# A change to a kernel

A Trainium2 kernel in raw Bass. Each change is traced through the code before it is run; then its result is given, and at the end why.

## The inputs

From the reference program:

~~~python
kernel_name = 'mk_lm_tower_d1_tok_ids768_r4_87e100'
~~~

The reference program's inputs, by name, type and shape:

~~~text
x: int32 [8, 1024]
mask_BS_i2_0: int32 [8, 1024]
L0_tok_token_table: float32 [8000, 192]
L0_tok_segm_table: float32 [3, 192]
L0_attn_qkv_weight: float32 [576, 192]
L0_attn_proj_weight: float32 [192, 192]
L0_ffn_w1: float32 [768, 192]
L0_ffn_b1: float32 [768]
L0_ffn_alpha_w1: float32 [768]
L0_ffn_alpha_a1: float32 [192]
L0_ffn_w2: float32 [192, 768]
L0_ffn_b2: float32 [192]
L0_ffn_alpha_w2: float32 [192]
L0_ffn_alpha_a2: float32 [768]
~~~

## The kernel

This version passes the check below. Parts that the changes do not touch are left out, as marked.

~~~python
from contextlib import ExitStack
import concourse.bass as bass
from concourse import mybir
F32 = mybir.dt.float32
F16 = mybir.dt.float16
BF16 = mybir.dt.bfloat16
I32 = mybir.dt.int32
ALU = mybir.AluOpType
ACT = mybir.ActivationFunctionType
X = mybir.AxisListType.X
P = 128
B, SEQ = 8, 1024
C = 192
H, D = 12, 16
HID = 768
TB = SEQ // P
TH = TB // 2
NQ = TH * P
HALVES = 2 * B
KC = C // 2
HB = HID // P
WB = 3 * C // KC
GH = 4
HG = H // GH
VE = D + 1
VW = H * VE + 2 * D - VE
GROUPS = 2 * H
UNITS = HG * TB
EPS = 1e-5
QN, QP = -8.0, 7.0
GELU_CLIP = 10.0
ROUND = 1.5 * 2.0 ** 23
MAGIC = float(0x5F3759DF)
QK_SCALE = 64.0
SCORE_SCALE = D ** -0.5 / QK_SCALE ** 2
ORDER = ("Y0 Y1 P0 Y2 Y3 A0 F0 A1 F1 A2 F2 A3 F3 B0 C0 B1 C1 r0 B2 C2 r1 B3 r2 C3 r3 R0 G0 G1 n0 G2 G3 n1 "
         "H0 H1 D0 H2 H3 L0 E0 D1 E1 n2 D2 E2 I0 I1 n3 D3 I2 I3 E3 X0 X1 X2 X3 X4 X5")
WORK = [(w[0], int(w[1])) for w in ORDER.split()]
JOBS = [w for w in WORK if w[0] in "ABCDEFGHIXY"]
BANKS = 3
X_UNIT = 21
LAG = {**dict.fromkeys("ABCDE", 2), **dict.fromkeys("FGHIX", -1), "Y": -2}
PER_HALF = {**dict.fromkeys("ABCDEFGHIY", TH), "X": HB}
EVACS = {"B": 2, "E": 2}
def job_half(kind, s):
    return s + LAG[kind]
def job_runs(kind, s0):
    return 0 <= job_half(kind, s0) < HALVES
def unit_work():
    units = [[] for _ in range(UNITS)]
    n = 0
    for kind, t in WORK:
        if kind == "X":
            units[X_UNIT].append((kind, t))
            continue
        units[max(n - 1, 0) // 2 if kind in "rRnLP" else n // 2].append((kind, t))
        n += kind not in "rRnLP"
    assert n <= 2 * X_UNIT
    return units
UNIT_WORK = unit_work()
def slots(u):
    work = UNIT_WORK[u]
    if u == X_UNIT:
        return work[:BANKS], work[BANKS:]
    first = [i for i, w in enumerate(work) if w in JOBS]
    cut = first[1] if len(first) > 1 else len(work)
    return work[:cut], work[cut:]
def bank_of(job):
    return JOBS.index(job) % BANKS
def job_before(job, s0):
    at = JOBS.index(job)
    for back in (0, 1):
        for other in reversed(JOBS[:at] if back == 0 else JOBS):
            if bank_of(other) == bank_of(job) and job_runs(other[0], s0 - back):
                return other, back
    return None
def layer(nc, x_tok, x_seg, tok_table, seg_table, w_qkv, w_proj, w1, b1, aw1, aa1, w2, b2, aw2, aa2,
          pos, out):
    ctx = ExitStack()
    with ctx:
        def sb(name, shape, dt=F32):
            return ctx.enter_context(nc.sbuf_tensor(name, shape, dt))
        def sem(name):
            return ctx.enter_context(nc.semaphore(name))
        h_all = sb("h_all", [P, B * TB * C])
        probs = sb("probs", [P, 2, GH, NQ])
        qT = sb("qT", [P, 2, H // 2, SEQ], F16)
        kA = sb("kA", [P, 2, H // 2, SEQ], F16)
        kB = sb("kB", [P, 2, H // 2, SEQ], F16)
        v_sb = sb("v_sb", [P, 2, TB, VW])
        hn = sb("hn", [P, TH, C])
        hT = sb("hT", [KC, TH, 2, P])
        stack = sb("stack", [P, 2, 2, H, 4, D], F16)
        o_sb = sb("o_sb", [P, HG, NQ])
        xq = sb("xq", [P, TH, C], BF16)
        xqT = sb("xqT", [KC, 2, NQ], BF16)
        gelu = sb("gelu", [P, HB, NQ])
        hq = sb("hq", [P, HB, NQ], BF16)
        o_nat, oT = hn, hT
        gelu_f = gelu[:].rearrange("p j n -> p (j n)")
        xf = gelu_f[:, 0:TH * C].rearrange("p (t c) -> p t c", c=C)
        qkn = gelu_f[:, 0:2 * C]
        y_sb = gelu_f[:, TH * C:2 * TH * C].rearrange("p (t c) -> p t c", c=C)
        sq = gelu_f[:, 2 * TH * C:4 * TH * C].rearrange("p (t c) -> p t c", c=2 * C)
        qk = hq[:].rearrange("p j n -> p (j n)").bitcast(F32).rearrange("p (t c) -> p t c", c=2 * C)
        st = sb("st", [P, TH, 6])
        mv = sb("mv", [P, TH, 2])
        va, ra, wa = sb("va", [P, TH]), sb("ra", [P, TH]), sb("wa", [P, TH])
        vq, rq, wq_ = (sb(n, [P, TH, GROUPS]) for n in ("vq", "rq", "wq_"))
        rsum = sb("rsum", [P, H])
        gate_sb = sb("gate_sb", [P, 1])
        wT = sb("wT", [KC, 2, 3 * C])
        wmean = sb("wmean", [KC, 2, GROUPS])
        wpT = sb("wpT", [KC, 2, C])
        w1T = sb("w1T", [KC, 2, HID], BF16)
        w2T = sb("w2T", [P, HB, C], BF16)
        a1, ia1, a2, ia2 = (sb(n, [P, 1]) for n in ("a1", "ia1", "a2", "ia2"))
# ... lines 118 to 135 left out
        w1_q = hq_f[:, 0:HB * C].rearrange("p (j c) -> p j c", c=C)
        w2_q = hq_f[0:KC, HB * C:HB * C + 2 * HID].rearrange("p (r h) -> p r h", h=HID)
        ps_s = ctx.enter_context(nc.psum_tensor("ps_s", [P, GH, NQ], F32))
        ps_o = ctx.enter_context(nc.psum_tensor("ps_o", [P, NQ], F32))
        ps_j = ctx.enter_context(nc.psum_tensor("ps_j", [P, BANKS, 512], F32))
        idx_loaded, w_loaded, aw_loaded = sem("idx_loaded"), sem("w_loaded"), sem("aw_loaded")
        pos_loaded, seg_added, tok_added = sem("pos_loaded"), sem("seg_added"), sem("tok_added")
        idx_ready, ident_ready, filled = sem("idx_ready"), sem("ident_ready"), sem("filled")
        pool_step, dve_step = sem("pool_step"), sem("dve_step")
        weights_q, weights_mm, weights_ready = sem("weights_q"), sem("weights_mm"), sem("weights_ready")
        hn_ready, stack_ready, xq_ready, hq_ready = (
            sem(n) for n in ("hn_ready", "stack_ready", "xq_ready", "hq_ready"))
        scores_mm, exp_done, heads_mm, heads_out = (
            sem(n) for n in ("scores_mm", "exp_done", "heads_mm", "heads_out"))
        out_ready, stored = sem("out_ready"), sem("stored")
        job_mm = {k: sem(f"{k}_mm") for k in PER_HALF}
        job_out = {k: sem(f"{k}_out") for k in PER_HALF}
        def nth(half, t, per):
            return half * per + (t + 1)
        def out_count(job, half):
            kind, t = job
            return (half * PER_HALF[kind] + (t + 1)) * EVACS.get(kind, 1)
        def h_tile(half, t):
            return h_all[:, bass.ds(half * (TH * C) + t * C, C)]
        def bank(job):
            return ps_j[:, bank_of(job), :]
        def bank16(job, dt):
            return ps_j[:, bank_of(job), :].bitcast(dt)
        def attends(s0):
            return 0 <= s0 < HALVES
        def halfsteps(eng, one):
            for s in range(-2, 2):
                one(s, s, s // 2)
            with eng.Fori(0, (B - 2) // 2) as turn:
                for k in range(4):
                    one(2 + k, turn * 4 + (2 + k), turn * 2 + (1 + k // 2))
            for s in range(HALVES - 2, HALVES + 2):
                one(s, s, s // 2)
        block = ctx.enter_context(nc.Block())
        @block.sync
        def _(sp):
            sp.dma_start(idx_in[:, 0], x_tok.rearrange("b (p j) -> p b j", j=TB)).then_inc(idx_loaded, 16)
            sp.dma_start(idx_in[:, 1], x_seg.rearrange("b (p j) -> p b j", j=TB)).then_inc(idx_loaded, 16)
            pos_v = pos.rearrange("(p j) c -> p (j c)", j=TB)
            def load_pos(b):
                sp.dma_start(h_all[:, b * TB * C:(b + 1) * TB * C], pos_v).then_inc(pos_loaded, 16)
                sp.wait_ge(pos_loaded, 16 * (b + 1))
            load_pos(0)
            sp.dma_start(wq_nat, w_qkv.rearrange("(r p) c -> p r c", p=KC)).then_inc(w_loaded, 16)
            sp.dma_start(wp_nat, w_proj.rearrange("(r p) c -> p r c", p=KC)).then_inc(w_loaded, 16)
            sp.dma_start(w1_nat, w1.rearrange("(p j) c -> p j c", j=HB)).then_inc(w_loaded, 16)
            sp.dma_start(w2_nat, w2.rearrange("(p r) h -> p r h", r=2)).then_inc(w_loaded, 16)
            for b in range(1, B):
                load_pos(b)
            def one(s0, s, b):
                if not job_runs("Y", s0):
                    return
                y = job_half("Y", s)
                sp.wait_ge(out_ready, nth(y, 0, 1))
                sp.dma_start(out_rows[:, bass.ds(b - 1, 1), s0 % 2 * TH * C:(s0 % 2 + 1) * TH * C],
                             h_all[:, bass.ds(y * (TH * C), TH * C)]).then_inc(stored, 16)
            out_rows = out.rearrange("b (p j) c -> p b (j c)", j=TB)
            halfsteps(sp, one)
            sp.wait_ge(stored, 16 * HALVES)
        @block.gpsimd
        def _(pool):
            def gather(table, which, b, done):
                for j in range(TB):
                    t = b * TB + j
                    nc.gpsimd.indirect_dma_start(
                        out=h_all[:, t * C:(t + 1) * C], out_offset=None, in_=table,
                        in_offset=bass.IndirectOffsetOnAxis(ap=idx[:, which, t:t + 1], axis=0),
                        compute_op=ALU.add).then_inc(done, 16)
            for m in (ident, ident_h, ident_b):
                nc.gpsimd.memset(m[:], 0.0).then_inc(pool_step, 1)
            for n, m in enumerate((ident, ident_h, ident_b)):
                pool.wait_ge(pool_step, n + 1)
                nc.gpsimd.affine_select(out=m[:], in_=m[:], compare_op=ALU.not_equal, fill=1.0, base=0,
                                        pattern=[[-1, P]], channel_multiplier=1).then_inc(ident_ready, 1)
            pool.wait_ge(idx_ready, 1)
            for b in range(B):
                pool.wait_ge(pos_loaded, 16 * (b + 1))
                gather(seg_table, 1, b, seg_added)
                pool.wait_ge(seg_added, 16 * TB * (b + 1))
                if b:
                    pool.wait_ge(tok_added, 16 * TB * b)
                gather(tok_table, 0, b, tok_added)
                if b < 2:
                    if b == 0:
                        pool.wait_ge(ident_ready, 3)
                    else:
                        pool.wait_ge(filled, 3 * b)
                    nc.gpsimd.memset(kA[P // 2:P, b].bitcast(F32), 0.0).then_inc(filled, 1)
                    pool.wait_ge(filled, 3 * b + 1)
                    nc.gpsimd.memset(kB[0:P // 2, b].bitcast(F32), 0.0).then_inc(filled, 1)
                    pool.wait_ge(filled, 3 * b + 2)
                    nc.gpsimd.memset(v_sb[:, b], 1.0).then_inc(filled, 1)
            def one(s0, s, b):
                if not job_runs("Y", s0):
                    return
                y = job_half("Y", s)
                pool.wait_ge(job_out["Y"], nth(y, TH - 1, TH))
                nc.gpsimd.tensor_tensor(y_sb, y_sb, b2_row[:].unsqueeze(1).broadcast_to([P, TH, C]),
                                        ALU.add).then_inc(pool_step, 1)
                pool.wait_ge(pool_step, y + 4)
                hv = h_all[:, bass.ds(y * (TH * C), TH * C)]
                nc.gpsimd.tensor_tensor(hv, hv, gelu_f[:, TH * C:2 * TH * C],
                                        ALU.add).then_inc(out_ready, 1)
            halfsteps(pool, one)
        @block.scalar
        def _(act):
            act.dma_start(aa1_in, aa1.unsqueeze(0).broadcast_to([P, C])).then_inc(aw_loaded, 16)
            act.dma_start(aa2_in, aa2.unsqueeze(0).broadcast_to([P, HID])).then_inc(aw_loaded, 16)
            act.dma_start(aw1_sb[:], aw1.rearrange("(p j) -> p j", j=HB)).then_inc(aw_loaded, 16)
            act.dma_start(b1_sb[:], b1.rearrange("(p j) -> p j", j=HB)).then_inc(aw_loaded, 16)
            act.dma_start(aw2c[:], aw2.rearrange("(p r) -> p r", r=2)).then_inc(aw_loaded, 16)
            act.dma_start(s2_row[:], aw2.unsqueeze(0).broadcast_to([P, C])).then_inc(aw_loaded, 16)
            act.dma_start(b2_row[:], b2.unsqueeze(0).broadcast_to([P, C])).then_inc(aw_loaded, 16)
            act.wait_ge(weights_ready, 1)
            def qk_out(s0, s, t):
                half = job_half("B", s)
                act.wait_ge(job_mm["B"], nth(half, t, TH))
                if job_half("B", s0) >= 1:
                    act.wait_ge(stack_ready, nth(half - 1, t, TH))
                if t == 0 and job_runs("X", s0 - 1):
                    act.wait_ge(hq_ready, nth(job_half("X", s - 1), HB - 1, HB))
                src = bank(("B", t))[:, 0:2 * C]
                nc.scalar.activation(qk[:, t], src, ACT.Copy).then_inc(job_out["B"], 1)
                nc.scalar.activation(sq[:, t], src, ACT.Square).then_inc(job_out["B"], 1)
            def v_out(s0, s, t):
                p0 = job_half("C", s0)
                act.wait_ge(job_mm["C"], nth(job_half("C", s), t, TH))
                nc.scalar.activation(v_sb[:, p0 // 2 % 2, p0 % 2 * TH + t, 0:H * VE].rearrange("p (h e) -> p h e", e=VE)[:, :, 0:D],
                                     bank(("C", t))[:, 0:C].rearrange("p (h d) -> p h d", d=D),
                                     ACT.Copy).then_inc(job_out["C"], 1)
            def gelu_out(s0, s, j):
                half = job_half("X", s)
                act.wait_ge(job_mm["X"], nth(half, j, HB))
                if j == 0 and job_runs("Y", s0):
                    act.wait_ge(out_ready, nth(job_half("Y", s), 0, 1))
                nc.scalar.activation(gelu[:, j], bank(("X", j)), ACT.Gelu, bias=b1_sb[:, j:j + 1],
                                     scale=s1_sb[:, j:j + 1]).then_inc(job_out["X"], 1)
            def exps(s0, s, u, pair):
                act.wait_ge(scores_mm, 2 * UNITS * s + (2 * u + pair + 1))
                nc.scalar.activation(probs[:, u % 2, 2 * pair:2 * pair + 2], ps_s[:, 2 * pair:2 * pair + 2],
                                     ACT.Exp, scale=SCORE_SCALE).then_inc(exp_done, 1)
            def one(s0, s, b):
                for u in range(UNITS):
                    work = slots(u)
                    if u == X_UNIT and job_runs("X", s0):
                        for j in range(HB):
                            gelu_out(s0, s, j)
                    for pair in range(2):
                        if attends(s0):
                            exps(s0, s, u, pair)
                        for kind, t in work[pair]:
                            if kind == "B" and job_runs("B", s0):
                                qk_out(s0, s, t)
                            if kind == "C" and job_runs("C", s0):
                                v_out(s0, s, t)
            halfsteps(act, one)
        @block.vector
        def _(dve):
            steps = {"done": 0, "turns": 0}
            def link(ins):
                steps["done"] += 1
                ins.then_inc(dve_step, 1)
                dve.wait_ge(dve_step, steps["turns"] + steps["done"])
            ts = nc.vector.tensor_scalar
            tt = nc.vector.tensor_tensor
            stt = nc.vector.scalar_tensor_tensor
            def rsqrt(y, v, w):
                link(ts(w.bitcast(I32), v.bitcast(I32), 1, None, ALU.logical_shift_right))
                link(ts(y.bitcast(I32), w.bitcast(I32), -1.0, MAGIC, ALU.mult, ALU.add))
                for _ in range(3):
                    link(stt(out=w, in0=y, scalar=-0.5, in1=y, op0=ALU.mult, op1=ALU.mult))
                    link(tt(w, w, v, ALU.mult))
                    link(stt(out=y, in0=w, scalar=1.5, in1=y, op0=ALU.add, op1=ALU.mult))
            def gate():
                nc.vector.memset(gate_sb[:], 0.0)
            def norm_stats(half):
                gate()
                for t in range(TH):
                    last = nc.vector.bn_stats(st[:, t], h_tile(half, t))
                link(last)
                gate()
                for t in range(TH):
                    last = nc.vector.bn_aggr(mv[:, t], st[:, t])
                link(last)
                link(ts(va[:], mv[:, :, 1], EPS, None, ALU.add))
                rsqrt(ra[:], va[:], wa[:])
            def first_norm(p0, p):
                if not 0 <= p0 < HALVES:
                    return
                b = p0 // 2
                dve.wait_ge(tok_added, (p - p0 % 2 + 2) * (TB * 8))
                norm_stats(p)
                if p0:
                    dve.wait_ge(job_mm["A"], nth(p - 1, TH - 1, TH))
                for t in range(TH):
                    ts(hn[:, t], h_tile(p, t), mv[:, t, 0:1], ra[:, t:t + 1],
                       ALU.subtract, ALU.mult).then_inc(hn_ready, 1)
            def quantise(dst, src, tmp, lo, hi):
                link(ts(tmp, src, lo, hi, ALU.max, ALU.min))
                return ts(dst, tmp, ROUND, -ROUND, ALU.add, ALU.add)
            def copy_out(job, half, dst, src):
                dve.wait_ge(job_mm[job[0]], nth(half, job[1], PER_HALF[job[0]]))
                nc.vector.tensor_copy(dst, src).then_inc(job_out[job[0]], 1)
            def squares_sum(s0, s, t):
                half = job_half("B", s)
                dve.wait_ge(job_out["B"], out_count(("B", t), half))
                link(nc.vector.tensor_reduce(vq[:, t], sq[:, t].rearrange("p (g d) -> p g d", d=D), X, ALU.add))
            def qk_rsqrt():
                link(ts(vq[:], vq[:], 1.0 / (D * QK_SCALE ** 2), EPS / QK_SCALE ** 2, ALU.mult, ALU.add))
                rsqrt(rq[:], vq[:], wq_[:])
            def split_qk(s0, s, t):
                half, h0 = job_half("D", s), job_half("D", s0)
                g = lambda a: a.rearrange("p (g d) -> p g d", d=D)
                if TH * h0 + t:
                    dve.wait_ge(stack_ready, half * TH + t)
                if job_runs("I", s0) and WORK.index(("n", t)) > WORK.index(("L", 0)):
                    dve.wait_ge(xq_ready, nth(job_half("I", s), 0, 1))
                link(tt(g(qkn), g(qk[:, t]), rq[:, t].unsqueeze(2).broadcast_to([P, GROUPS, D]), ALU.mult))
                if TH * h0 + t >= 2:
                    dve.wait_ge(job_mm["E"], half * TH + (t - 1))
                for n, (hi, lo) in enumerate((((0, 2, 1), (2, 4, 1)), ((0, 4, 2), (1, 4, 2)))):
                    src = qkn[:, n * C:(n + 1) * C].rearrange("p (h d) -> p h d", d=D)
                    src = src.unsqueeze(2).broadcast_to([P, H, 2, D])
                    part = stack[:, t % 2, n]
                    high = part[:, :, hi[0]:hi[1]:hi[2], :]
                    nc.vector.tensor_copy(high, src).then_inc(dve_step, 1)
                    steps["done"] += 1
                dve.wait_ge(dve_step, steps["turns"] + steps["done"])
                for n, (hi, lo) in enumerate((((0, 2, 1), (2, 4, 1)), ((0, 4, 2), (1, 4, 2)))):
                    src = qkn[:, n * C:(n + 1) * C].rearrange("p (h d) -> p h d", d=D)
                    src = src.unsqueeze(2).broadcast_to([P, H, 2, D])
                    part = stack[:, t % 2, n]
                    high = part[:, :, hi[0]:hi[1]:hi[2], :]
                    last = tt(part[:, :, lo[0]:lo[1]:lo[2], :], src, high, ALU.subtract)
                last.then_inc(stack_ready, 1)
            def head_outputs(s0, s, group):
                dve.wait_ge(heads_mm, UNITS * s + TB * (group + 1))
                nc.vector.tensor_copy(o_sb[:, group], ps_o[:]).then_inc(heads_out, 1)
            def second_norm(s0, s):
                half = job_half("I", s)
                norm_stats(half)
                link(ts(ra[:], ra[:], ia1[:], None, ALU.mult))
                for t in range(TH):
                    last = ts(xf[:, t], h_tile(half, t), mv[:, t, 0:1], ra[:, t:t + 1],
                              ALU.subtract, ALU.mult)
                link(last)
                quantise(xq[:], xf, xf, QN, QP).then_inc(xq_ready, 1)
            def job_result(s0, s, kind, t):
                if not job_runs(kind, s0):
                    return
                half, h0 = job_half(kind, s), job_half(kind, s0)
                job = (kind, t)
                ps = bank(job)
                tile = h0 % 2 * TH + t
                par = h0 // 2 % 2
                if kind == "A":
                    copy_out(job, half, hT[:, t], ps[0:KC, 0:2 * P].rearrange("p (k n) -> p k n", k=2))
                if kind == "D":
                    copy_out(job, half, qT[:, par, :, tile * P:(tile + 1) * P],
                             bank16(job, F16)[:, 0:HB * P].rearrange("p (i n) -> p i n", n=P))
                if kind == "E":
                    for lo, dst in ((0, kA), (P // 2, kB)):
                        copy_out(job, half, dst[lo:lo + P // 2, par, :, tile * P:(tile + 1) * P],
                                 bank16(job, F16)[lo:lo + P // 2, 0:HB * P].rearrange("p (i n) -> p i n", n=P))
                if kind == "F":
                    dve.wait_ge(job_mm["F"], nth(half, t, TH))
                    heads = ps[:, 0:H * 2 * D].rearrange("p (h e) -> p h e", e=2 * D)
                    if h0 or t:
                        dve.wait_ge(job_out["F"], half * TH + t)
                    link(nc.vector.reciprocal(rsum[:], heads[:, :, D]))
                    tt(o_nat[:, t].rearrange("p (h d) -> p h d", d=D), heads[:, :, 0:D],
                       rsum[:].unsqueeze(2).broadcast_to([P, H, D]), ALU.mult).then_inc(job_out["F"], 1)
                if kind == "G":
                    copy_out(job, half, oT[:, t], ps[0:KC, 0:2 * P].rearrange("p (k n) -> p k n", k=2))
                if kind == "H":
                    dve.wait_ge(job_mm["H"], nth(half, t, TH))
                    tt(h_tile(half, t), ps[:, 0:C], h_tile(half, t), ALU.add).then_inc(job_out["H"], 1)
                    if t == TH - 1:
                        dve.wait_ge(job_out["H"], nth(half, t, TH))
                if kind == "I":
                    copy_out(job, half, xqT[:, :, t * P:(t + 1) * P],
# ... lines 422 to 432 left out
            def start():
                dve.wait_ge(idx_loaded, 32)
                for w, rows in ((0, tok_table.shape[0]), (1, seg_table.shape[0])):
                    link(ts(idx_f[:, w], idx_in[:, w], 0.0, float(rows), ALU.is_lt, ALU.mult))
                    link(tt(idx_f[:, w], idx_f[:, w], idx_in[:, w], ALU.add))
                    last = ts(idx[:, w], idx_f[:, w].rearrange("p b j -> p (b j)"), 0.0, float(rows - 1),
                              ALU.max, ALU.min)
                last.then_inc(idx_ready, 1)
                dve.wait_ge(aw_loaded, 16 * 7)
                for a, ia, src, n in ((a1, ia1, aa1_in, C), (a2, ia2, aa2_in, HID)):
                    link(nc.vector.tensor_reduce(a[:], src, X, ALU.add))
                    link(ts(a[:], a[:], 1.0 / n, None, ALU.mult))
                    link(nc.vector.reciprocal(ia[:], a[:]))
                link(ts(bound[:], ia2[:], -GELU_CLIP, None, ALU.mult))
                link(stt(out=bound[:], in0=ia2[:], scalar=GELU_CLIP, in1=bound[:], op0=ALU.mult, op1=ALU.max))
                link(ts(qhi[:], bound[:], QP, None, ALU.min))
                link(ts(qlo[:], bound[:], -1.0, QN, ALU.mult, ALU.max))
                link(ts(s1_sb[:], aw1_sb[:], a1[:], None, ALU.mult))
                link(ts(s2_row[:], s2_row[:], a2[:], None, ALU.mult))
                link(nc.vector.reciprocal(iaw1[:], aw1_sb[:]))
                link(nc.vector.reciprocal(iaw2[:], aw2c[:]))
                dve.wait_ge(w_loaded, 16 * 4)
                for nat, q, ia, n in ((w1_nat, w1_q, iaw1, HB), (w2_nat, w2_q, iaw2, 2)):
                    for j in range(n):
                        last = ts(nat[:, j], nat[:, j], ia[:, j:j + 1], None, ALU.mult)
                    link(last)
                    quantise(q, nat, nat, QN, QP).then_inc(weights_q, 1)
                dve.wait_ge(weights_mm, 1)
                for k in range(2):
                    last = nc.vector.tensor_copy(wT[:, k, 0:2 * C], ps_j[0:KC, k, 0:2 * C])
                last = nc.vector.tensor_copy(wT[:, :, 2 * C:3 * C],
                                             ps_j[0:KC, 2, 0:2 * C].rearrange("p (k c) -> p k c", k=2))
                link(last)
                nc.vector.tensor_copy(wpT[:], ps_o[0:KC, 0:2 * C].rearrange("p (k c) -> p k c", k=2))
                for k in range(2):
                    g = wT[:, k, 0:2 * C].rearrange("p (g d) -> p g d", d=D)
                    link(nc.vector.tensor_reduce(wmean[:, k], g, X, ALU.add))
                    link(ts(wmean[:, k], wmean[:, k], -1.0 / D, None, ALU.mult))
                    link(tt(g, g, wmean[:, k].unsqueeze(2).broadcast_to([KC, GROUPS, D]), ALU.add))
                dve.wait_ge(weights_mm, 2)
                for k in range(2):
                    nc.vector.tensor_copy(w1T[:, k], ps_s[0:KC, k].bitcast(BF16)[:, 0:HID])
                for lo, n in ((0, 4), (4, 2)):
                    for j in range(n):
                        last = nc.vector.tensor_copy(
                            w2T[:, lo + j].rearrange("p (c r) -> p c r", r=2),
                            ps_s[:, 2 + lo // 4].bitcast(BF16)[:, j * C:(j + 1) * C].rearrange("p (r c) -> p c r", r=2))
                link(last)
                dve.wait_ge(filled, 6)
                nc.vector.tensor_copy(a1[:], a1[:]).then_inc(weights_ready, 1)
            def one(s0, s):
                for u in range(UNITS):
                    for n, work in enumerate(slots(u)):
                        if n == 1 and u % TB == 0:
                            if u == 0 and attends(s0 - 1):
                                head_outputs(s0 - 1, s - 1, HG - 1)
                            elif u and attends(s0):
                                head_outputs(s0, s, u // TB - 1)
                        for kind, t in work:
                            if kind == "r" and job_runs("B", s0):
                                squares_sum(s0, s, t)
                            elif kind == "R" and job_runs("B", s0):
                                qk_rsqrt()
                            elif kind == "n" and job_runs("D", s0):
                                split_qk(s0, s, t)
                            elif kind == "L" and job_runs("I", s0):
                                second_norm(s0, s)
                            elif kind == "P":
                                first_norm(s0 + 2, s + 2)
                            elif kind in job_out:
                                job_result(s0, s, kind, t)
            start()
# ... lines 505 to 516 left out
        def _(pe):
            mm = nc.tensor.matmul
            def start():
                pe.wait_ge(ident_ready, 3)
                pe.wait_ge(w_loaded, 16 * 4)
                for k in range(2):
                    cols = slice(k * KC, (k + 1) * KC)
                    for r in range(4):
                        nc.tensor.transpose(ps_j[0:KC, k, r * KC:(r + 1) * KC], wq_nat[:, r, cols], ident[0:KC, 0:KC])
                    for r in range(2):
                        nc.tensor.transpose(ps_j[0:KC, 2, k * C + r * KC:k * C + (r + 1) * KC],
                                            wq_nat[:, 4 + r, cols], ident[0:KC, 0:KC])
                    for r in range(2):
                        last = nc.tensor.transpose(ps_o[0:KC, k * C + r * KC:k * C + (r + 1) * KC],
                                                   wp_nat[:, r, cols], ident[0:KC, 0:KC])
                last.then_inc(weights_mm, 1)
                pe.wait_ge(weights_q, 2)
                for k in range(2):
                    for j in range(HB):
                        nc.tensor.transpose(ps_s[0:KC, k].bitcast(BF16)[:, j * P:(j + 1) * P],
                                            w1_q[:, j, k * KC:(k + 1) * KC], ident_b[:])
                for j in range(HB):
                    for r in range(2):
                        at = j % 4 * C + r * KC
                        last = nc.tensor.transpose(ps_s[:, 2 + j // 4].bitcast(BF16)[:, at:at + KC],
                                                   w2_q[:, r, j::HB], ident_b[0:KC, 0:KC])
                last.then_inc(weights_mm, 1)
                pe.wait_ge(weights_ready, 1)
            def scores(s0, s, u):
                par, nh = s0 // 2 % 2, s0 % 2
                group, m = divmod(u, TB)
                if u == 0 and nh == 0:
                    pe.wait_ge(job_out["D"], (s + 2) * TH)
                    pe.wait_ge(job_out["E"], (s + 2) * TH * 2)
                for j in range(GH):
                    if j % 2 == 0 and (u or attends(s0 - 1)):
                        pe.wait_ge(exp_done, 2 * UNITS * s + (2 * u - 1 + j // 2))
                    head = GH * group + j
                    k = kA if head % 2 == 0 else kB
# ... lines 556 to 559 left out
            def heads(s0, s, u):
                par = s0 // 2 % 2
                group, m = divmod(u, TB)
                if u == 0 and s0 % 2 == 0:
                    pe.wait_ge(job_out["C"], (s + 2) * TH)
                if m == 0 and (group or attends(s0 - 1)):
                    pe.wait_ge(heads_out, HG * s + group)
                pe.wait_ge(exp_done, 2 * UNITS * s + (2 * u + 2))
                for j in range(GH):
                    last = mm(ps_o[32 * j:32 * j + 2 * D, :], v_sb[:, par, m, (GH * group + j) * VE:(GH * group + j) * VE + 2 * D],
                              probs[:, u % 2, j], start=(m == 0), stop=(m == TB - 1))
                last.then_inc(heads_mm, 1)
            def job(s0, s, kind, t):
                if not job_runs(kind, s0):
                    return
                half, h0 = job_half(kind, s), job_half(kind, s0)
                prior = job_before((kind, t), s0)
                if prior:
                    (pk, pt), back = prior
                    pe.wait_ge(job_out[pk], out_count((pk, pt), job_half(pk, s - back)))
                ps = bank((kind, t))
                if kind == "A":
                    pe.wait_ge(hn_ready, nth(half, t, TH))
                    for k in range(2):
                        last = nc.tensor.transpose(ps[0:KC, k * P:(k + 1) * P], hn[:, t, k * KC:(k + 1) * KC], ident[:])
                if kind == "B":
                    pe.wait_ge(job_out["A"], nth(half, t, TH))
                if kind in "BC":
                    lo, hi = (0, 2 * C) if kind == "B" else (2 * C, 3 * C)
                    for k in range(2):
                        last = mm(ps[:, 0:hi - lo], hT[:, t, k], wT[:, k, lo:hi], start=(k == 0), stop=(k == 1))
                if kind in "DE":
                    pe.wait_ge(stack_ready, nth(half, t, TH))
                    for i in range(H // 2):
                        src = stack[:, t % 2, "DE".index(kind), 2 * i:2 * i + 2].rearrange("p h a d -> p (h a d)")
                        last = nc.tensor.transpose(bank16((kind, t), F16)[:, i * P:(i + 1) * P], src, ident_h[:])
                if kind == "F":
                    if t == 0:
                        pe.wait_ge(heads_out, nth(half, HG - 1, HG))
                    for g in range(HG):
                        last = nc.tensor.transpose(ps[:, g * P:(g + 1) * P], o_sb[:, g, t * P:(t + 1) * P], ident[:])
                if kind == "G":
                    pe.wait_ge(job_out["F"], nth(half, t, TH))
                    for k in range(2):
                        last = nc.tensor.transpose(ps[0:KC, k * P:(k + 1) * P], o_nat[:, t, k * KC:(k + 1) * KC], ident[:])
                if kind == "H":
                    pe.wait_ge(job_out["G"], nth(half, t, TH))
                    for k in range(2):
                        last = mm(ps[:, 0:C], oT[:, t, k], wpT[:, k], start=(k == 0), stop=(k == 1))
                if kind == "I":
                    if t == 0:
                        pe.wait_ge(xq_ready, nth(half, 0, 1))
                    for k in range(2):
                        last = nc.tensor.transpose(bank16((kind, t), BF16)[0:KC, k * P:(k + 1) * P],
                                                   xq[:, t, k * KC:(k + 1) * KC], ident_b[:])
                if kind == "X":
                    if t == 0:
                        pe.wait_ge(job_out["I"], nth(half, TH - 1, TH))
                    for k in range(2):
                        last = mm(ps, w1T[:, k, t * P:(t + 1) * P], xqT[:, k], start=(k == 0), stop=(k == 1))
                if kind == "Y":
                    if t == 0:
                        pe.wait_ge(hq_ready, nth(half, HB - 1, HB))
                    for j in range(HB):
                        last = mm(ps[:, 0:C], hq[:, j, t * P:(t + 1) * P], w2T[:, j], start=(j == 0), stop=(j == HB - 1))
                last.then_inc(job_mm[kind], 1)
            def one(s0, s, b):
                for u in range(UNITS):
                    first, second = slots(u)
                    if u == X_UNIT:
                        for kind, t in first:
                            job(s0, s, kind, t)
                        first = []
                    if attends(s0):
                        scores(s0, s, u)
                    for kind, t in first:
                        if kind in job_mm:
                            job(s0, s, kind, t)
                    if u and attends(s0):
                        heads(s0, s, u - 1)
                    elif not u and attends(s0 - 1):
                        heads(s0 - 1, s - 1, UNITS - 1)
                    for kind, t in second:
                        if kind in job_mm:
                            job(s0, s, kind, t)
            start()
            halfsteps(pe, one)
LINKS_PER_TURN = 4 * 75
_INS = ['x', 'mask_BS_i2_0', 'L0_tok_token_table', 'L0_tok_segm_table', 'L0_attn_qkv_weight',
        'L0_attn_proj_weight', 'L0_ffn_w1', 'L0_ffn_b1', 'L0_ffn_alpha_w1', 'L0_ffn_alpha_a1',
        'L0_ffn_w2', 'L0_ffn_b2', 'L0_ffn_alpha_w2', 'L0_ffn_alpha_a2']
def positions():
    import numpy as np
    at = np.arange(SEQ, dtype=np.float32)[:, None]
    ids = np.arange(C, dtype=np.float32)[None, :]
    even_exp = np.floor(ids / np.float32(2.0)) * np.float32(2.0) / np.float32(C)
    angle = at / np.power(np.float32(10000.0), even_exp)
    return np.where(np.arange(C) % 2 == 0, np.sin(angle), np.cos(angle)).astype(np.float32)
def kernel(**inputs):
# ... lines 659 to 663 left out
    for name, a in [(n, inputs[n]) for n in _INS] + [("positions", positions())]:
        a = np.ascontiguousarray(a)
        arrays[f"in_{name}"] = a
        args.append(nc.dram_tensor(f"in_{name}", a.shape, mybir.dt.from_np(a.dtype), kind="ExternalInput").ap())
    out = nc.dram_tensor("out", (B, SEQ, C), F32, kind="ExternalOutput").ap()
# ... lines 669 to 672 left out
~~~

## The check

Each version is built for the chip and then run in the instruction-level simulator with its race detector on. The run must end, and the outputs must be finite and agree with the reference within bounds. A version can fail by a data race, a semaphore race, a deadlock, NaN or inf, wrong values, a read of memory that it has not written, or a refusal by the build. The simulator fills memory that was never written with NaN and refuses most reads of bytes that still belong to an earlier tile.

## Change 1, to the kernel above

~~~diff
--- before.py
+++ after.py
@@ -33,12 +33,36 @@
 MAGIC = float(0x5F3759DF)
 QK_SCALE = 64.0
 SCORE_SCALE = D ** -0.5 / QK_SCALE ** 2
-ORDER = ("Y0 Y1 P0 Y2 Y3 A0 F0 A1 F1 A2 F2 A3 F3 B0 C0 B1 C1 r0 B2 C2 r1 B3 r2 C3 r3 R0 G0 G1 n0 G2 G3 n1 "
-         "H0 H1 D0 H2 H3 L0 E0 D1 E1 n2 D2 E2 I0 I1 n3 D3 I2 I3 E3 X0 X1 X2 X3 X4 X5")
-WORK = [(w[0], int(w[1])) for w in ORDER.split()]
-JOBS = [w for w in WORK if w[0] in "ABCDEFGHIXY"]
+PLAN = """
+Y0 ; Y1
+Y2 ; Y3 P0
+F0 ; F1
+F2 ;
+F3 A0 ; A1 A2
+A3 B0 ; C0 G0
+B1 C1 ; G1 r0
+B2 ; C2 G2 r1
+B3 ; C3 G3 r2
+H0 ;
+H1 ; H2 r3
+H3 ; l0 R0
+; n0
+D0 ; E0 n1 m0
+D1 ; E1
+n2 I0 ; I1
+D2 ; E2 n3
+I2 ; I3
+X0 X1 X2 ; X3 X4 X5
+D3 ; E3
+"""
+JOB_KINDS = "ABCDEFGHIXY"
+UNIT_WORK = [[[(w[0], int(w[1])) for w in half.split()] for half in line.split(";")]
+             for line in PLAN.strip().split("\n")]
+UNIT_WORK += [[[], []]] * (UNITS - len(UNIT_WORK))
+WORK = [w for unit in UNIT_WORK for part in unit for w in part]
+JOBS = [w for w in WORK if w[0] in JOB_KINDS]
 BANKS = 3
-X_UNIT = 21
+X_UNIT = next(u for u, unit in enumerate(UNIT_WORK) if ("X", 0) in unit[0])
 LAG = {**dict.fromkeys("ABCDE", 2), **dict.fromkeys("FGHIX", -1), "Y": -2}
 PER_HALF = {**dict.fromkeys("ABCDEFGHIY", TH), "X": HB}
 EVACS = {"B": 2, "E": 2}
@@ -46,25 +70,6 @@
     return s + LAG[kind]
 def job_runs(kind, s0):
     return 0 <= job_half(kind, s0) < HALVES
-def unit_work():
-    units = [[] for _ in range(UNITS)]
-    n = 0
-    for kind, t in WORK:
-        if kind == "X":
-            units[X_UNIT].append((kind, t))
-            continue
-        units[max(n - 1, 0) // 2 if kind in "rRnLP" else n // 2].append((kind, t))
-        n += kind not in "rRnLP"
-    assert n <= 2 * X_UNIT
-    return units
-UNIT_WORK = unit_work()
-def slots(u):
-    work = UNIT_WORK[u]
-    if u == X_UNIT:
-        return work[:BANKS], work[BANKS:]
-    first = [i for i, w in enumerate(work) if w in JOBS]
-    cut = first[1] if len(first) > 1 else len(work)
-    return work[:cut], work[cut:]
 def bank_of(job):
     return JOBS.index(job) % BANKS
 def job_before(job, s0):
@@ -88,7 +93,7 @@
         kA = sb("kA", [P, 2, H // 2, SEQ], F16)
         kB = sb("kB", [P, 2, H // 2, SEQ], F16)
         v_sb = sb("v_sb", [P, 2, TB, VW])
-        hn = sb("hn", [P, TH, C])
+        o_nat = sb("o_nat", [P, TH, C])
         hT = sb("hT", [KC, TH, 2, P])
         stack = sb("stack", [P, 2, 2, H, 4, D], F16)
         o_sb = sb("o_sb", [P, HG, NQ])
@@ -96,8 +101,9 @@
         xqT = sb("xqT", [KC, 2, NQ], BF16)
         gelu = sb("gelu", [P, HB, NQ])
         hq = sb("hq", [P, HB, NQ], BF16)
-        o_nat, oT = hn, hT
+        oT = hT
         gelu_f = gelu[:].rearrange("p j n -> p (j n)")
+        hn = gelu_f[:, 0:TH * C].rearrange("p (t c) -> p t c", c=C)
         xf = gelu_f[:, 0:TH * C].rearrange("p (t c) -> p t c", c=C)
         qkn = gelu_f[:, 0:2 * C]
         y_sb = gelu_f[:, TH * C:2 * TH * C].rearrange("p (t c) -> p t c", c=C)
@@ -106,7 +112,8 @@
         st = sb("st", [P, TH, 6])
         mv = sb("mv", [P, TH, 2])
         va, ra, wa = sb("va", [P, TH]), sb("ra", [P, TH]), sb("wa", [P, TH])
-        vq, rq, wq_ = (sb(n, [P, TH, GROUPS]) for n in ("vq", "rq", "wq_"))
+        st2, mv2, ra2 = sb("st2", [P, TH, 6]), sb("mv2", [P, TH, 2]), sb("ra2", [P, TH])
+        vq, rq, wq_ = (sb(n, [P, TH, GROUPS + 1]) for n in ("vq", "rq", "wq_"))
         rsum = sb("rsum", [P, H])
         gate_sb = sb("gate_sb", [P, 1])
         wT = sb("wT", [KC, 2, 3 * C])
@@ -139,7 +146,8 @@
         ps_o = ctx.enter_context(nc.psum_tensor("ps_o", [P, NQ], F32))
         ps_j = ctx.enter_context(nc.psum_tensor("ps_j", [P, BANKS, 512], F32))
         idx_loaded, w_loaded, aw_loaded = sem("idx_loaded"), sem("w_loaded"), sem("aw_loaded")
-        pos_loaded, seg_added, tok_added = sem("pos_loaded"), sem("seg_added"), sem("tok_added")
+        pos_loaded = sem("pos_loaded")
+        seg_added, tok_added = ([sem(f"{n}{i}") for i in range(2)] for n in ("seg_added", "tok_added"))
         idx_ready, ident_ready, filled = sem("idx_ready"), sem("ident_ready"), sem("filled")
         pool_step, dve_step = sem("pool_step"), sem("dve_step")
         weights_q, weights_mm, weights_ready = sem("weights_q"), sem("weights_mm"), sem("weights_ready")
@@ -199,9 +207,9 @@
             sp.wait_ge(stored, 16 * HALVES)
         @block.gpsimd
         def _(pool):
-            def gather(table, which, b, done):
-                for j in range(TB):
-                    t = b * TB + j
+            def gather(table, which, half, done):
+                for j in range(TH):
+                    t = half * TH + j
                     nc.gpsimd.indirect_dma_start(
                         out=h_all[:, t * C:(t + 1) * C], out_offset=None, in_=table,
                         in_offset=bass.IndirectOffsetOnAxis(ap=idx[:, which, t:t + 1], axis=0),
@@ -212,24 +220,29 @@
                 pool.wait_ge(pool_step, n + 1)
                 nc.gpsimd.affine_select(out=m[:], in_=m[:], compare_op=ALU.not_equal, fill=1.0, base=0,
                                         pattern=[[-1, P]], channel_multiplier=1).then_inc(ident_ready, 1)
+            def fill(n, dst, value):
+                if n == 0:
+                    pool.wait_ge(ident_ready, 3)
+                else:
+                    pool.wait_ge(filled, n)
+                nc.gpsimd.memset(dst, value).then_inc(filled, 1)
+            def constant_parts(b):
+                fill(3 * b, kA[P // 2:P, b].bitcast(F32), 0.0)
+                fill(3 * b + 1, kB[0:P // 2, b].bitcast(F32), 0.0)
+                fill(3 * b + 2, v_sb[:, b], 1.0)
             pool.wait_ge(idx_ready, 1)
-            for b in range(B):
-                pool.wait_ge(pos_loaded, 16 * (b + 1))
-                gather(seg_table, 1, b, seg_added)
-                pool.wait_ge(seg_added, 16 * TB * (b + 1))
-                if b:
-                    pool.wait_ge(tok_added, 16 * TB * b)
-                gather(tok_table, 0, b, tok_added)
-                if b < 2:
-                    if b == 0:
-                        pool.wait_ge(ident_ready, 3)
-                    else:
-                        pool.wait_ge(filled, 3 * b)
-                    nc.gpsimd.memset(kA[P // 2:P, b].bitcast(F32), 0.0).then_inc(filled, 1)
-                    pool.wait_ge(filled, 3 * b + 1)
-                    nc.gpsimd.memset(kB[0:P // 2, b].bitcast(F32), 0.0).then_inc(filled, 1)
-                    pool.wait_ge(filled, 3 * b + 2)
-                    nc.gpsimd.memset(v_sb[:, b], 1.0).then_inc(filled, 1)
+            for half in range(HALVES + 1):
+                if half < HALVES:
+                    pool.wait_ge(pos_loaded, 16 * (half // 2 + 1))
+                    gather(seg_table, 1, half, seg_added[half % 2])
+                    if half < 2:
+                        constant_parts(half)
+                if half:
+                    prior = half - 1
+                    pool.wait_ge(seg_added[prior % 2], 16 * TH * (prior // 2 + 1))
+                    if prior >= 2:
+                        pool.wait_ge(tok_added[prior % 2], 16 * TH * (prior // 2))
+                    gather(tok_table, 0, prior, tok_added[prior % 2])
             def one(s0, s, b):
                 if not job_runs("Y", s0):
                     return
@@ -264,10 +277,19 @@
                 nc.scalar.activation(sq[:, t], src, ACT.Square).then_inc(job_out["B"], 1)
             def v_out(s0, s, t):
                 p0 = job_half("C", s0)
+                if t == 0 and p0 in (0, 2):
+                    act.wait_ge(filled, 3 * (p0 // 2 + 1))
                 act.wait_ge(job_mm["C"], nth(job_half("C", s), t, TH))
                 nc.scalar.activation(v_sb[:, p0 // 2 % 2, p0 % 2 * TH + t, 0:H * VE].rearrange("p (h e) -> p h e", e=VE)[:, :, 0:D],
                                      bank(("C", t))[:, 0:C].rearrange("p (h d) -> p h d", d=D),
                                      ACT.Copy).then_inc(job_out["C"], 1)
+            def q_out(s0, s, t):
+                p0 = job_half("D", s0)
+                tile = p0 % 2 * TH + t
+                act.wait_ge(job_mm["D"], nth(job_half("D", s), t, TH))
+                nc.scalar.activation(qT[:, p0 // 2 % 2, :, tile * P:(tile + 1) * P],
+                                     bank16(("D", t), F16)[:, 0:H // 2 * P].rearrange("p (i n) -> p i n", n=P),
+                                     ACT.Copy).then_inc(job_out["D"], 1)
             def gelu_out(s0, s, j):
                 half = job_half("X", s)
                 act.wait_ge(job_mm["X"], nth(half, j, HB))
@@ -281,7 +303,7 @@
                                      ACT.Exp, scale=SCORE_SCALE).then_inc(exp_done, 1)
             def one(s0, s, b):
                 for u in range(UNITS):
-                    work = slots(u)
+                    work = UNIT_WORK[u]
                     if u == X_UNIT and job_runs("X", s0):
                         for j in range(HB):
                             gelu_out(s0, s, j)
@@ -293,6 +315,8 @@
                                 qk_out(s0, s, t)
                             if kind == "C" and job_runs("C", s0):
                                 v_out(s0, s, t)
+                            if kind == "D" and job_runs("D", s0):
+                                q_out(s0, s, t)
             halfsteps(act, one)
         @block.vector
         def _(dve):
@@ -313,7 +337,7 @@
                     link(stt(out=y, in0=w, scalar=1.5, in1=y, op0=ALU.add, op1=ALU.mult))
             def gate():
                 nc.vector.memset(gate_sb[:], 0.0)
-            def norm_stats(half):
+            def norm_stats(half, st, mv):
                 gate()
                 for t in range(TH):
                     last = nc.vector.bn_stats(st[:, t], h_tile(half, t))
@@ -322,16 +346,17 @@
                 for t in range(TH):
                     last = nc.vector.bn_aggr(mv[:, t], st[:, t])
                 link(last)
-                link(ts(va[:], mv[:, :, 1], EPS, None, ALU.add))
-                rsqrt(ra[:], va[:], wa[:])
             def first_norm(p0, p):
                 if not 0 <= p0 < HALVES:
                     return
-                b = p0 // 2
-                dve.wait_ge(tok_added, (p - p0 % 2 + 2) * (TB * 8))
-                norm_stats(p)
+                dve.wait_ge(tok_added[p0 % 2], (p - p0 % 2 + 2) * (TH * 8))
+                norm_stats(p, st, mv)
+                link(ts(va[:], mv[:, :, 1], EPS, None, ALU.add))
+                rsqrt(ra[:], va[:], wa[:])
                 if p0:
                     dve.wait_ge(job_mm["A"], nth(p - 1, TH - 1, TH))
+                if job_runs("X", p0 - 3):
+                    dve.wait_ge(hq_ready, nth(job_half("X", p - 3), HB - 1, HB))
                 for t in range(TH):
                     ts(hn[:, t], h_tile(p, t), mv[:, t, 0:1], ra[:, t:t + 1],
                        ALU.subtract, ALU.mult).then_inc(hn_ready, 1)
@@ -344,18 +369,26 @@
             def squares_sum(s0, s, t):
                 half = job_half("B", s)
                 dve.wait_ge(job_out["B"], out_count(("B", t), half))
-                link(nc.vector.tensor_reduce(vq[:, t], sq[:, t].rearrange("p (g d) -> p g d", d=D), X, ALU.add))
-            def qk_rsqrt():
-                link(ts(vq[:], vq[:], 1.0 / (D * QK_SCALE ** 2), EPS / QK_SCALE ** 2, ALU.mult, ALU.add))
-                rsqrt(rq[:], vq[:], wq_[:])
+                link(nc.vector.tensor_reduce(vq[:, t, 0:GROUPS], sq[:, t].rearrange("p (g d) -> p g d", d=D), X, ALU.add))
+            def second_stats(s0, s):
+                norm_stats(job_half("H", s), st2, mv2)
+                link(ts(vq[:, :, GROUPS], mv2[:, :, 1], EPS, None, ALU.add))
+            def roots(s0):
+                if job_runs("B", s0):
+                    v = vq[:, :, 0:GROUPS]
+                    link(ts(v, v, 1.0 / (D * QK_SCALE ** 2), EPS / QK_SCALE ** 2, ALU.mult, ALU.add))
+                lo = 0 if job_runs("B", s0) else GROUPS
+                hi = GROUPS + 1 if job_runs("H", s0) else GROUPS
+                if lo < hi:
+                    rsqrt(rq[:, :, lo:hi], vq[:, :, lo:hi], wq_[:, :, lo:hi])
             def split_qk(s0, s, t):
                 half, h0 = job_half("D", s), job_half("D", s0)
                 g = lambda a: a.rearrange("p (g d) -> p g d", d=D)
                 if TH * h0 + t:
                     dve.wait_ge(stack_ready, half * TH + t)
-                if job_runs("I", s0) and WORK.index(("n", t)) > WORK.index(("L", 0)):
+                if job_runs("I", s0) and WORK.index(("n", t)) > WORK.index(("m", 0)):
                     dve.wait_ge(xq_ready, nth(job_half("I", s), 0, 1))
-                link(tt(g(qkn), g(qk[:, t]), rq[:, t].unsqueeze(2).broadcast_to([P, GROUPS, D]), ALU.mult))
+                link(tt(g(qkn), g(qk[:, t]), rq[:, t, 0:GROUPS].unsqueeze(2).broadcast_to([P, GROUPS, D]), ALU.mult))
                 if TH * h0 + t >= 2:
                     dve.wait_ge(job_mm["E"], half * TH + (t - 1))
                 for n, (hi, lo) in enumerate((((0, 2, 1), (2, 4, 1)), ((0, 4, 2), (1, 4, 2)))):
@@ -378,10 +411,9 @@
                 nc.vector.tensor_copy(o_sb[:, group], ps_o[:]).then_inc(heads_out, 1)
             def second_norm(s0, s):
                 half = job_half("I", s)
-                norm_stats(half)
-                link(ts(ra[:], ra[:], ia1[:], None, ALU.mult))
+                link(ts(ra2[:], rq[:, :, GROUPS], ia1[:], None, ALU.mult))
                 for t in range(TH):
-                    last = ts(xf[:, t], h_tile(half, t), mv[:, t, 0:1], ra[:, t:t + 1],
+                    last = ts(xf[:, t], h_tile(half, t), mv2[:, t, 0:1], ra2[:, t:t + 1],
                               ALU.subtract, ALU.mult)
                 link(last)
                 quantise(xq[:], xf, xf, QN, QP).then_inc(xq_ready, 1)
@@ -395,9 +427,6 @@
                 par = h0 // 2 % 2
                 if kind == "A":
                     copy_out(job, half, hT[:, t], ps[0:KC, 0:2 * P].rearrange("p (k n) -> p k n", k=2))
-                if kind == "D":
-                    copy_out(job, half, qT[:, par, :, tile * P:(tile + 1) * P],
-                             bank16(job, F16)[:, 0:HB * P].rearrange("p (i n) -> p i n", n=P))
                 if kind == "E":
                     for lo, dst in ((0, kA), (P // 2, kB)):
                         copy_out(job, half, dst[lo:lo + P // 2, par, :, tile * P:(tile + 1) * P],
@@ -478,11 +507,10 @@
                             w2T[:, lo + j].rearrange("p (c r) -> p c r", r=2),
                             ps_s[:, 2 + lo // 4].bitcast(BF16)[:, j * C:(j + 1) * C].rearrange("p (r c) -> p c r", r=2))
                 link(last)
-                dve.wait_ge(filled, 6)
                 nc.vector.tensor_copy(a1[:], a1[:]).then_inc(weights_ready, 1)
             def one(s0, s):
                 for u in range(UNITS):
-                    for n, work in enumerate(slots(u)):
+                    for n, work in enumerate(UNIT_WORK[u]):
                         if n == 1 and u % TB == 0:
                             if u == 0 and attends(s0 - 1):
                                 head_outputs(s0 - 1, s - 1, HG - 1)
@@ -491,11 +519,13 @@
                         for kind, t in work:
                             if kind == "r" and job_runs("B", s0):
                                 squares_sum(s0, s, t)
-                            elif kind == "R" and job_runs("B", s0):
-                                qk_rsqrt()
+                            elif kind == "l" and job_runs("H", s0):
+                                second_stats(s0, s)
+                            elif kind == "R":
+                                roots(s0)
                             elif kind == "n" and job_runs("D", s0):
                                 split_qk(s0, s, t)
-                            elif kind == "L" and job_runs("I", s0):
+                            elif kind == "m" and job_runs("I", s0):
                                 second_norm(s0, s)
                             elif kind == "P":
                                 first_norm(s0 + 2, s + 2)
@@ -546,6 +576,8 @@
                 par, nh = s0 // 2 % 2, s0 % 2
                 group, m = divmod(u, TB)
                 if u == 0 and nh == 0:
+                    if s0 <= 2:
+                        pe.wait_ge(filled, 3 * (s0 // 2 + 1))
                     pe.wait_ge(job_out["D"], (s + 2) * TH)
                     pe.wait_ge(job_out["E"], (s + 2) * TH * 2)
                 for j in range(GH):
@@ -625,7 +657,7 @@
                 last.then_inc(job_mm[kind], 1)
             def one(s0, s, b):
                 for u in range(UNITS):
-                    first, second = slots(u)
+                    first, second = UNIT_WORK[u]
                     if u == X_UNIT:
                         for kind, t in first:
                             job(s0, s, kind, t)
@@ -644,7 +676,7 @@
                             job(s0, s, kind, t)
             start()
             halfsteps(pe, one)
-LINKS_PER_TURN = 4 * 75
+LINKS_PER_TURN = 4 * 64
 _INS = ['x', 'mask_BS_i2_0', 'L0_tok_token_table', 'L0_tok_segm_table', 'L0_attn_qkv_weight',
         'L0_attn_proj_weight', 'L0_ffn_w1', 'L0_ffn_b1', 'L0_ffn_alpha_w1', 'L0_ffn_alpha_a1',
         'L0_ffn_w2', 'L0_ffn_b2', 'L0_ffn_alpha_w2', 'L0_ffn_alpha_a2']
~~~

### Trace

1. The hunks, in diff order.
 - `PLAN` replaces `ORDER`, `unit_work` and `slots`; `JOBS`, `bank_of` and `X_UNIT` follow from it.
 - `o_nat` becomes its own buffer. `hn` becomes `gelu_f[:, 0:TH*C]`, the bytes of `xf` and `qkn`.
 - New `st2`, `mv2`, `ra2`; `vq`, `rq`, `wq_` gain a 25th column.
 - `seg_added` and `tok_added` become pairs. Gathers run per half, with fills among them.
 - `v_out` and `scores` wait on `filled`; the wait before `weights_ready` goes.
 - D is evacuated by ScalarE in `q_out`.
 - `norm_stats` loses its root. `second_stats`, `roots` and `m` replace `R` and `L`.
 - `LINKS_PER_TURN` becomes 4*64.

2. Plan indices. The lines give 20 units, X at unit 18 and D3/E3 at 19. JOBS: Y 0-3, F 4-7, A 8-11, B0 12, C0 13, G0 14, B1 15, C1 16, G1 17, B2 18, C2 19, G2 20, B3 21, C3 22, G3 23, H 24-27, D0 28, E0 29, D1 30, E1 31, I0 32, I1 33, D2 34, E2 35, I2 36, I3 37, X 38-43, D3 44, E3 45. There are 46 jobs. Banks follow `% 3`. At wrap, Y0 waits for E3 (bank 0), Y1 for X5 (bank 1) and Y2 for D3 (bank 2). In the last step, s0=17, D and E did not run at 16, so `job_before` picks X4, X5 and X3. Every reuse waits on the last occupant's `job_out`.

3. Does the link constant hold? Per half-step: first_norm 2+1+11=14, r 4, l 3, R 1+11=12, n 4*3=12, m 1+1+1=3, F 4. That is 52. The old code: 14+4+12+12+17+4=63 out of 75, so the omitted branches hold 12. 52+12=64, which matches.

4. `hn` over gelu, at the write. P0 in step s writes half s+2 into floats 0..767. The gelu data there was read by the previous step's hq quantisation; `if job_runs("X", p0 - 3)` waits `hq_ready` for X half s-2, the half processed in step s-1. At s0=2: p0=4, p0-3=1, half 0 runs. At s0=1: p0-3=0, half -1, no wait and no X yet. The previous n3 read of `qkn` is earlier on VectorE, and the linked stats between it and `hn` wait on later instructions of that FIFO queue. PE's previous `hn` reads are covered by `job_mm["A"]`.

5. `hn` until it is consumed. PE reads it at A0..A3 (units 4-5). The next writers are n0 (`qkn`, unit 12), m0 (`xf`, unit 13) and gelu (unit 18). VectorE passes the A3 `copy_out`, which waits A_mm, before n0. `y_sb` is 768..1535 and `sq` 1536..3071, both disjoint from `hn`. Closed.

6. Could ScalarE's gelu overwrite `qkn` before n3 has read it? X0 waits `job_out["I"]` for I3. VectorE does n3 in unit 16 and I3 in unit 17, so gelu follows n3. The same order protects `qk`, which shares bytes with `hq`. n2 and n3 wait `xq_ready`, being after m0; n1's reads precede m0's `xf` writes by the `ra2` link. Closed.

7. `hT`/`oT` is shared and G is now interleaved with B and C. G0 writes slot 0 after G0's transpose, issued after B0 and C0; G1 follows C1, G2 follows C2, G3 follows C3. The Trainium skill on TensorE says matmuls finish in program order, so G_mm implies B and C have read the slot. `o_nat[:, t]` is overwritten after F_mm, later on PE than the previous G.

8. `o_sb`: F0..F3 read it in units 2-4. `head_outputs` for the new group 0 is at unit 8, after VectorE waited F_mm. F0 waits `heads_out`, met by the copy in unit 0. Closed.

9. Gathers. Iteration 2 issues seg for half 2 on `seg_added[0]`; then half 1 waits `seg_added[1]` ≥ 64. Half 0's 64 was waited in iteration 1, so each semaphore has one batch in flight. Tok 2 waits `tok_added[0]` ≥ 64 first. VectorE waits `(p - p0%2 + 2)*32`: p=0 gives 64, p=5 gives 192, p=15 gives 512 = 16*4*8. The skill on DMA wants the full count between accumulates on the same bytes, and the seg wait precedes each tok gather.

10. Fills. They count 1..6, each waiting for the one before. C in half 0 waits 3, half 2 waits 6, before ScalarE writes `v_sb`. Scores at s0=0 wait 3 and at s0=2 wait 6. E's copies write the opposite partition halves of kA/kB from the fills, so they need no order. Does the removed wait before `weights_ready` protect anything else? Identities have `ident_ready`; nothing else visible rests on it. The fills had no order against weight staging before either, only `idx_ready`, which remains.

11. `q_out`: fp16 PSUM read, fp16 SBUF write, legal by the skill's read rule. It waits D_mm, which follows the previous batch's scores on PE, so the qT parity is free. Did the removed VectorE D wait guard `stack`? n_t waits E_mm of tile t-2, and D precedes E on PE. n0 of half h needs count 4h-1 (tile 2), n1 needs 4h (tile 3, unit 19 of the previous step). Enough.

12. Statistics. H3 waits H_out, then l0 reads `h_tile` for s-1 and links `vq[:, :, 24]`. `roots` takes 0:24 at s0=-2..0, 0:25 at 1..13 and 24:25 at 14..16, so only written columns are read. r3 (unit 10) precedes R0 (unit 11). m0 reads column 24 and `mv2` after linked writes. The bitcast of a strided slice keeps the element size.

13. Deadlock hunt. ScalarE unit 13 waits D0, needing n0, which needs R0, H3 and B3, all earlier. n2 needs E0_mm, behind heads(12) and unit 12 exps. n3 needs E1_mm, behind heads(13) and D0's evacuation. D2 needs n2 (unit 15). In unit 18 gelu 3 needs X3, behind scores(18) with exp_done offset 36 from unit 17, and X0's bank released by gelu 0. D3 waits X3's output and E3 waits X4's; both are earlier. The last `head_outputs` of a step runs in unit 0, before F0. No cycle is found.

14. Space. `hn` leaves and `o_nat` enters at 3072 bytes. New: 96+32+16+3*16 = 192 bytes per partition. The printed buffers already come close to 208 KiB, but lines 118 to 135 are left out, so the total cannot be formed.

15. Forecast. Nothing examined fails. The riskiest new access is the `hn` write over gelu, closed by the linked stats before it, with the `hq_ready` wait with p0-3 repeating that order, and by n3 before I3 before X0. What remains open is the unseen space total and the unseen X and Y branches. A pass is forecast.

Verdict before the run: it passes the check (chance of passing: 83 in 100).

### Result

The version passed the check.

## Why change 1 passed

A near version failed with a data race:

~~~text
RaceCondition: Single-core race (core 0)
WRITE(hT) without proper synchronization with prior op READ(hT) which is PE instruction #545, but this WRITE is only synchronized with PE instructions through #540.
Prior Instruction I-6265 :  PE Matmult wait:S[G_out]>=2 out=[dt.float32@ps_j_set+1024:[[1536, 128], [1, 192]]] in=[dt.float32@wT_set+384:[[1152, 96], [1, 192]], dt.float32@hT_set+512:[[1024, 96], [1, 128]]] start_tensor_calc=True stop_tensor_calc=False tile_size=(128, 128) tile_position=(0, 0) 
Current Instruction I-2952 : DVE TensorCopy wait:S[G_mm]>=3 out=[dt.float32@hT_set+512:[[1024, 96], [1, 256]]] in=[dt.float32@ps_j_set+512:[[1536, 96], [1, 256]]]  update:S[G_out]++1
~~~

From that version to this one:

~~~diff
--- before.py
+++ after.py
@@ -42,6 +42,7 @@
 A3 B0 ; C0 G0
 B1 C1 ; G1 r0
-B2 G2 ; C2 r1
-B3 G3 ; C3 r2 H0
+B2 ; C2 G2 r1
+B3 ; C3 G3 r2
+H0 ;
 H1 ; H2 r3
 H3 ; l0 R0
@@ -52,5 +53,4 @@
 D2 ; E2 n3
 I2 ; I3
-;
 X0 X1 X2 ; X3 X4 X5
 D3 ; E3
@@ -94,5 +94,5 @@
         kB = sb("kB", [P, 2, H // 2, SEQ], F16)
         v_sb = sb("v_sb", [P, 2, TB, VW])
-        hn = sb("hn", [P, TH, C])
+        o_nat = sb("o_nat", [P, TH, C])
         hT = sb("hT", [KC, TH, 2, P])
         stack = sb("stack", [P, 2, 2, H, 4, D], F16)
@@ -102,6 +102,7 @@
         gelu = sb("gelu", [P, HB, NQ])
         hq = sb("hq", [P, HB, NQ], BF16)
-        o_nat, oT = hn, hT
+        oT = hT
         gelu_f = gelu[:].rearrange("p j n -> p (j n)")
+        hn = gelu_f[:, 0:TH * C].rearrange("p (t c) -> p t c", c=C)
         xf = gelu_f[:, 0:TH * C].rearrange("p (t c) -> p t c", c=C)
         qkn = gelu_f[:, 0:2 * C]
@@ -355,4 +356,6 @@
                 if p0:
                     dve.wait_ge(job_mm["A"], nth(p - 1, TH - 1, TH))
+                if job_runs("X", p0 - 3):
+                    dve.wait_ge(hq_ready, nth(job_half("X", p - 3), HB - 1, HB))
                 for t in range(TH):
                     ts(hn[:, t], h_tile(p, t), mv[:, t, 0:1], ra[:, t:t + 1],
~~~

The easiest place to break is `oT = hT`. Job G's copy writes `oT[:, t]`, the bytes that B and C of the same tile read as `hT[:, t, k]`. VectorE's copy waits only for `G_mm`, so it is ordered after C only if PE issues C of that tile before G.

The plan keeps this with `B2 ; C2 G2 r1` and `B3 ; C3 G3 r2`. The Trainium skill says matmuls complete in program order, so `G_mm` then covers B and C.

The near version had `B2 G2 ; C2 r1`. Its message names a TensorCopy waiting `G_mm>=3`, which is G2 of half 0, writing `hT_set+512`, which is slot 2 at 256 floats per slot. The earlier read is a Matmult with `wT_set+384`, and 384 is `2 * C`, so it is C2. It writes `ps_j_set+1024`, bank 2, as index 20 gives in that plan. G2 there has index 19 and bank 1, matching `ps_j_set+512`. C2 was issued after G2, so the write was synchronised only through #540 and the read is #545. `B3 G3 ; C3 r2 H0` has the same fault for slot 3, likely, not run alone.

The same diff also ends `o_nat, oT = hn, hT`. By reading, not by a run of its own, that alias was a second fault in the near version: P0 wrote `hn` in unit 1, and F0 to F2 overwrote `o_nat[:, 0]` to `o_nat[:, 2]`, the same bytes, before PE issued A0 in unit 4. Moving `hn` onto `gelu_f` is a separate risk, closed by the linked stats and root before the `hn` write; the added `hq_ready` wait only repeats that order for the quantisation. The version without that wait is not run.

On a chip. No chip run of this version is shown, and a pass in the simulator leaves that open.

The trace in hindsight. The forecast was right. Step 7 decided it: it checked G0 to G3 against C0 to C3, which is the near version's fault. Steps 4 to 6 close the `hn` alias.

Step 11 is false in "follows the previous batch's scores": in step s, D serves batch s//2 + 1 while scores for batch s//2 still run. The `qT` parity last belonged to batch s//2 - 1, whose scores ended earlier on PE, so the conclusion stands.

Steps 3, 10 and 14 lean on left-out lines: the 12 remaining links, the weight staging and the space total. The result settles that the build fits and that no race was detected from the removed `filled` wait. The near version's message names only the `hT` race.

To carry over. When a job list is reordered and two jobs' outputs alias one buffer that PE reads, and the overwriting copy waits only for a PE job's semaphore, check for each tile that every reader of the old contents is issued on PE before that job.
